# A change to a kernel

A Trainium2 kernel in raw Bass. Each change is traced through the code before it is run; then its result is given, and at the end why.

## The inputs

From the reference program:

~~~python
kernel_name = 'mk_cond_seq_d2_seqx_r8_f9d781'
~~~

The reference program's inputs, by name, type and shape:

~~~text
x: float32 [4, 256, 256]
pos_BxS: int32 [4, 256]
cond_2048: float32 [4, 256]
L0_cond_ln1_w: float32 [256]
L0_cond_ln1_tw: float32 [256, 256]
L0_cond_ln2_w: float32 [256]
L0_cond_ln2_tw: float32 [256, 256]
L0_cond_Wq: float32 [256, 256]
L0_cond_Wk: float32 [32, 256]
L0_cond_Wv: float32 [32, 256]
L0_cond_Wo: float32 [256, 256]
L0_cond_Wg: float32 [1024, 256]
L0_cond_Wu: float32 [1024, 256]
L0_cond_Wd: float32 [256, 1024]
L1_cond_W_ada: float32 [512, 256]
L1_cond_b_ada: float32 [512]
L1_cond_Wq: float32 [256, 256]
L1_cond_Wkd: float32 [64, 256]
L1_cond_Wku: float32 [64, 64]
L1_cond_Wvu: float32 [64, 64]
L1_cond_Wo: float32 [256, 256]
~~~

## The kernel

This version passes the check below. Parts that the changes do not touch are left out, as marked.

~~~python
from contextlib import ExitStack
import numpy as np
import concourse.bass as bass
from concourse import mybir
ALU = mybir.AluOpType
ACT = mybir.ActivationFunctionType
AX_X = mybir.AxisListType.X
F32 = mybir.dt.float32
F32R = mybir.dt.float32r
BF16 = mybir.dt.bfloat16
I32 = mybir.dt.int32
P = 128
B, S, C = 4, 256, 256
RING = 8
NT = B * S // P
HALVES = S // P
CF = C // P
# ... lines 18 to 20 left out
NI = INTER // P
EPS0 = 1e-6
H1, D1, G1 = 16, 16, 4
LATENT = 64
KV1 = G1 * D1
# ... lines 26 to 34 left out
KT1W = 128 + 165
KCOL = [0, 128, 128 + 37]
WIDE = 162
# ... lines 38 to 45 left out
def shape_constants():
# ... lines 47 to 51 left out
    rope_q = np.stack([table[h * P:(h + 1) * P] for h in range(HALVES)], axis=1)
    rope_k = np.stack([table[k] for k in KEYS], axis=1)
    for (q0, q1), keys in zip(QUERIES, KEYS):
        for q in range(q0, q1):
            assert all(masked(q, k) or k in keys for k in range(S))
    wide = (KEYS[1] + KEYS[2][KCOL[1] + 128 - KCOL[2]:])[:WIDE]
    mask = np.zeros((P, P + WIDE + S), np.float32)
    for p in range(P):
        mask[p, 0:P] = [masked(p, k) for k in KEYS[0]]
        mask[p, P:P + WIDE] = [masked(P + p, k) for k in wide]
        for (q0, q1), keys in zip(QUERIES, KEYS):
            mask[p, P + WIDE + q0:P + WIDE + q1] = [masked(q, keys[p]) for q in range(q0, q1)]
# ... lines 64 to 71 left out
def context_rows(layer):
    heads = [((2 * side + slot) * (2, 4)[layer] + k * (1, 2)[layer]) for side in range(2) for k in range(2) for slot in range(2)]
    width = (D0, 2 * D1)[layer]
    return np.concatenate([np.arange(width) + h * (D0, D1)[layer] for h in heads])
def build_two_blocks(nc, d, out):
    with ExitStack() as ctx:
        def sb(name, shape, dt=F32):
            return ctx.enter_context(nc.sbuf_tensor(name, shape, dt))
        def sem(name):
            return ctx.enter_context(nc.semaphore(name))
        bank = [ctx.enter_context(nc.psum_tensor(f"bank{i}", [P, 512], F32)) for i in range(8)]
# ... lines 83 to 85 left out
        mask_b = sb("mask_b", [P, P + WIDE + S], BF16)
        ones2 = sb("ones2", [P, D1])
        inv_freq = sb("inv_freq", [P, D0 // 2])
        rope_q1 = sb("rope_q1", [P, HALVES, 3, D1 // 2])
# ... lines 90 to 114 left out
        area = sb("area", [P, NI * B * S], F32R)
        kT = area[:, 0:B * S]
        k_parts = area[:, B * S:B * S + 2 * 4 * D0].rearrange("p (n c) -> p n c", n=2)
        qT = sb("qT", [P, B, H0, S], F32R)
        v0 = sb("v0", [P, NT, 2 * D0])
        neg_max = sb("neg_max", [P, 2, 2 * H1])
        max_parts = sb("max_parts", [P, 2, HALVES, 2 * H1], F32R)
        max_parts0 = max_parts[:, :, :, 0:2 * H0].rearrange("p n s (a h) -> p n s a h", a=2)
        max_parts1 = max_parts[:].rearrange("p n s (r a m) -> p n s m r a", r=2, a=2)
        max_rows = sb("max_rows", [2 * H1, 2, S], F32R)
        room = sb("room", [P, 8192])
        probs = room[:, 0:RING * 512].rearrange("p (n c) -> p n c", n=RING)
        sums_v = room[:, RING * 512:(RING + 2) * 512].rearrange("p (n c) -> p n c", n=2)
        early = room[:]
# ... lines 129 to 132 left out
        mask_f = early[:, 4 * CF * C:4 * CF * C + P + WIDE + S]
# ... lines 134 to 149 left out
        q0_parts = h_hi[:, :, 0:H0 * 3 * D0].rearrange("p n (h a c) -> p n h a c", h=H0, a=3)
        q1_parts = h_hi[:].rearrange("p n (h a c) -> p n h a c", h=H1, a=4)
        h_lo = sb("h_lo", [P, CF, B * S], F32R)
        mlp_room = sb("mlp_room", [P, 4 * 512])
        silu = mlp_room[:, 0:1024].rearrange("p (n c) -> p n c", n=2)
        prod = mlp_room[:, 1024:2048].rearrange("p (n c) -> p n c", n=2)
        stage = mlp_room[:, :].rearrange("p (n c) -> p n c", n=2)
        act_hi = qT[:].rearrange("p b h s -> p (b h s)").rearrange("p (j t) -> p j t", j=NI)
        act_lo = area[:].rearrange("p (j t) -> p j t", j=NI)
# ... lines 159 to 165 stand in the diff
        v1_rooms = [(mlp_room, i) for i in range(7)] + [(w_qkv[:].rearrange("p f o -> p (f o)"), i) for i in range(2)] + [(v1_more, i) for i in range(3)]
        v1 = [[v1_rooms[3 * b + c][0][:, v1_rooms[3 * b + c][1] * V1W:(v1_rooms[3 * b + c][1] + 1) * V1W] for c in range(3)] for b in range(B)]
        qT1 = qT[:, :, :, :]
        ld_cond = sem("ld_cond"); ld_x = [sem(f"ld_x{i}") for i in range(2)]; ld_xt = [sem(f"ld_xt{b}") for b in range(B)]; ld_tab = sem("ld_tab")
        ld_qkv = sem("ld_qkv"); ld_wo0 = sem("ld_wo0"); ld_mlp = [sem(f"ld_mlp{i}") for i in range(2)]
        ld_cond2 = sem("ld_cond2"); ld_l1 = sem("ld_l1"); ld_id = sem("ld_id"); stored = sem("stored")
        const_ready = sem("const_ready")
        split_w = sem("split_w")
        cond1_done = sem("cond1_done"); cond2_done = sem("cond2_done")
        s_ready = sem("s_ready")
        sumsq_done = sem("sumsq_done"); meansq_done = sem("meansq_done"); rstd_done = sem("rstd_done")
        prep = sem("prep")
        trig_done = sem("trig_done"); table_ready = sem("table_ready")
        hT_ready = sem("hT_ready"); qkv_done = sem("qkv_done"); v0_done = sem("v0_done")
        rope_mul = sem("rope_mul"); rope_add = sem("rope_add"); hi_done = sem("hi_done"); lo_done = sem("lo_done")
        qk_turned = sem("qk_turned"); qT_act = sem("qT_act"); qT_dve = sem("qT_dve"); kT_done = sem("kT_done")
        s_done = sem("s_done"); max_done = sem("max_done"); max_hi = sem("max_hi"); max_split = sem("max_split")
        mt_done = sem("mt_done"); mt_copied = sem("mt_copied"); m_rows = [sem(f"m_rows{i}") for i in range(2)]
        st_done = sem("st_done"); exp_done = sem("exp_done"); pv_done = sem("pv_done")
        recip_done = sem("recip_done"); ctx_done = sem("ctx_done"); ct_done = sem("ct_done"); ctxT_done = sem("ctxT_done")
        wo_done = sem("wo_done"); x1_done = sem("x1_done")
        xn_done = sem("xn_done"); xnT_done = sem("xnT_done"); hhi_done = sem("hhi_done"); hlo_done = sem("hlo_done")
        gate_done = sem("gate_done"); up_done = sem("up_done"); silu_done = sem("silu_done"); prod_done = sem("prod_done")
        acthi_done = sem("acthi_done"); actlo_done = sem("actlo_done"); down_done = sem("down_done"); x2_done = sem("x2_done")
        bn_done = sem("bn_done"); mv_done = sem("mv_done"); ln_done = sem("ln_done"); lnT_done = sem("lnT_done"); h1_done = sem("h1_done")
        c_done = sem("c_done"); cT_done = sem("cT_done"); kv_done = sem("kv_done"); v1_done = sem("v1_done"); kmul_done = sem("kmul_done")
# ... lines 192 to 198 stand in the diff
            return (0 if layer == 0 else B * S_UNITS[0]) + b * S_UNITS[layer] + u
        def st_unit(layer, b, i):
# ... lines 201 to 209 stand in the diff
        SLOTS = B * ST_UNITS
        PV_LAG = 2
        AT_TURN_MAX, AT_COPY_MAX = 4 - ST_UNITS, 5 - ST_UNITS
        AT_SUMS, AT_TOK, AT_NORM = (7, 11), (8, 12), (9, 13)
        AT_TURN, AT_CTXT, AT_OUT, AT_RESIDUAL, AT_SQUARES, AT_SECOND = 14, 15, 16, 17, 18, 19
        AT_COND2, AT_VECTORS = 21, 22
        AT_SCALE_XN, AT_TURN_XN, AT_H_HI, AT_H_LO = (23, 23, 28, 28), (24, 25, 29, 30), (25, 26, 30, 31), (26, 27, 31, 32)
        def ready(slot, slots):
            return [t for t, at in enumerate(slots) if at == slot]
        def due(slot, offset):
            b, rest = divmod(slot - offset, ST_UNITS)
            return [b] if rest == 0 and 0 <= b < B else []
        EARLY = ({5: 2, 6: 3, 7: 3}, {2: 2, 3: 2, 4: 3, 5: 3, 6: 2})
        FIRST = (1, 2)
        def early_units(layer, t):
            first = sum(n for at, n in EARLY[layer].items() if at < t)
            return range(first, first + EARLY[layer].get(t, 0))
        def score_units(layer, slot):
            per = S_UNITS[layer]
            upto = lambda n: min(B * per, (n + 13) * per // ST_UNITS, per + FIRST[layer] + 2 * (n + 1))
# ... lines 230 to 235 stand in the diff
        def _(sp):
            def load(dst, name, done, pat=None, **kw):
                src = d[name]
                sp.dma_start(dst, src.rearrange(pat, **kw) if pat else src).then_inc(done, 16)
            load(cond_t[:], "cond_t", ld_cond, "(f p) b -> p f b", p=P)
            load(ln_w[:], "ln_w", ld_cond)
            load(tw1, "tw1", ld_cond, "(f p) o -> p f o", p=P)
            for b in range(B):
                sp.dma_start(hT[:, :, b * S:(b + 1) * S], d["x_t"].rearrange("(f p) t -> p f t", p=P)[:, :, b * S:(b + 1) * S]).then_inc(ld_xt[b], 16)
# ... lines 245 to 256 left out
            for layer in range(2):
                for b in range(B):
# ... lines 259 to 263 left out
                    for par in range(2):
                        at = 64 * par + 3 * D1
                        sp.dma_start(qT1[at:at + 2, b, :, :].bitcast(F32),
                                     rows[H1 * par:H1 * par + H1, :]).then_inc(m_rows[b % 2], 16)
# ... lines 268 to 272 left out
        def _(pool):
            pool.memset(minus_half[:], -0.5).then_inc(const_ready, 1)
            pool.memset(v0[:, :, D0:2 * D0], 1.0).then_inc(const_ready, 1)
            def rstd0(i):
                pool.wait_ge(meansq_done, i + 1)
                pool.tensor_tensor(rstd[:, 0, 4 * i:4 * i + 4], meansq[:, 0, 4 * i:4 * i + 4], minus_half[:, 0:4], ALU.pow).then_inc(rstd_done, 1)
# ... lines 279 to 282 left out
            for i in range(2):
                pool.tensor_scalar(k_parts[:, i, 3 * D0:4 * D0].rearrange("p (a c) -> p a c", a=2),
                                   ones2[:, :].unsqueeze(1).broadcast_to([P, 2, D1]), 1.0, 1.0,
                                   ALU.mult, ALU.mult).then_inc(k_ones, 1)
# ... lines 287 to 312 left out
            def load_chunk(n):
                dst = stage[:, n % 2, :] if n < 2 * CF else stage[:, n % 2, :].rearrange("p (j o) -> p j o", o=C)
                pool.dma_start(dst, chunks[n][0]).then_inc(ld_mlp[n % 2], 16)
            def split_chunk(n):
                _, hi, lo = chunks[n]
                src = stage[:, n % 2, :] if n < 2 * CF else stage[:, n % 2, :].rearrange("p (j o) -> p j o", o=C)
                pool.wait_ge(ld_mlp[n % 2], 16 * (n // 2 + 1))
                pool.tensor_scalar(hi, src, 1.0, 1.0, ALU.mult, ALU.mult).then_inc(split_w, 1)
                pool.wait_ge(split_w, 2 * n + 1)
                pool.tensor_tensor(lo, src, hi, ALU.subtract).then_inc(split_w, 1)
# ... lines 323 to 329 left out
            for b in range(B):
                pool.wait_ge(meansq_done, 3 + b)
                pool.tensor_tensor(rstd[:, 1, 2 * b:2 * b + 2], meansq[:, 1, 2 * b:2 * b + 2], minus_half[:, 0:2], ALU.pow).then_inc(rstd_done, 1)
            def rstd1(t):
                pool.wait_ge(meansq_done, 3 + B + t)
                pool.tensor_tensor(rstd[:, 2, t:t + 1], meansq[:, 2, t:t + 1], minus_half[:, 0:1], ALU.pow).then_inc(rstd_done, 1)
            def around_v1(tiles):
                for tile in tiles:
                    pieces = tile[:, 0:4 * G1 * D1].rearrange("p (g a e) -> p g a e", g=G1, a=4)
                    pool.memset(pieces[:, :, 0:3:2, :], 0.0).then_inc(v1_filled, 1)
                    pool.memset(pieces[:, :, 3, :], 1.0).then_inc(v1_filled, 1)
                    pool.memset(tile[:, 4 * G1 * D1:], 0.0).then_inc(v1_filled, 1)
# ... lines 342 to 347 left out
            def q1_lo(t):
# ... lines 349 to 351 left out
                pool.tensor_tensor(q[:, :, 1, :], roped[:, n, 0:C].rearrange("p (h c) -> p h c", h=H1), q[:, :, 0, :], ALU.subtract).then_inc(q1lo, 1)
            v1_tiles = [tile for of_batch in v1 for tile in of_batch]
            around_v1(v1_tiles[9:])
            for t in range(3):
                rstd1(t)
            pool.wait_ge(up_done, 2 * NI)
            for i in range(2):
                pool.tensor_scalar(k1_parts[i][:, :, :, 3 * D1:4 * D1].rearrange("p m r e -> p (m r) e"),
# ... lines 360 to 371 stand in the diff
                    q1_lo(t - 1)
            q1_lo(NT - 1)
        @block.tensor
        def _(pe):
            def mm(o, l, r, start=True, stop=True):
                return pe.matmul(o, l, r, start=start, stop=stop, skip_group_check=True)
            pe.wait_ge(ld_cond, 48)
            for f in range(CF):
                for k in range(CF):
                    last = mm(bank[7][:, B * f:B * f + B], tw1[:, k, f * P:(f + 1) * P], cond_t[:, k, :], k == 0, k == CF - 1)
            last.then_inc(cond1_done, 1)
            def project0(t):
# ... lines 384 to 388 left out
                for k in range(CF):
                    last = mm(bank[n][:, 0:QK0 + D0], hT[:, k, t * P:(t + 1) * P], w_qkv[:, k, :], k == 0, k == CF - 1)
                last.then_inc(qkv_done, 1)
            def turn0(t):
                n = t % 2
                pe.wait_ge(lo_done, t + 1)
                if t == 0:
                    pe.wait_ge(const_ready, 3)
                    pe.wait_ge(k_ones, 2)
# ... lines 398 to 400 left out
                for h in range(H0):
                    parts = q0_parts[:, n, h].rearrange("p a c -> p (a c)")
                    last = mm(bank[2 + 2 * n + h // 4][0:3 * D0, (h % 4) * P:(h % 4 + 1) * P], parts, ident_r[:])
# ... lines 404 to 408 left out
                mm(bank[6][:, 0:P], k_parts[:, n, :], ident_r[:]).then_inc(qk_turned, 1)
            def scores(layer, b, u):
                unit = s_unit(layer, b, u)
                o = bank[BANK_S[unit % 2]]
                if u == 0 and layer == 0:
                    pe.wait_ge(qT_act, 2 * b + 2)
                    pe.wait_ge(qT_dve, 2 * b + 2)
                    pe.wait_ge(kT_done, 2 * b + 2)
                    if b == 0:
                        pe.wait_ge(rope_mul, NT)
                        pe.wait_ge(v0_done, NT)
# ... lines 420 to 427 stand in the diff
                        pe.wait_ge(v1_done, B)
                        pe.wait_ge(kmul_done, B)
                if unit >= 2 and not (layer == 1 and b == 0 and u < 2):
                    pe.wait_ge(max_done, unit - 1)
                if layer == 0:
                    half, pair = divmod(u, 4)
                    for j in range(2):
# ... lines 435 to 449 stand in the diff
                pe.wait_ge(max_split, n + 1)
                if layer == 0 and b == 0:
                    pe.wait_ge(s_ready, 2)
                elif b == 0:
                    pe.wait_ge(x1_done, B)
                    pe.wait_ge(q1mul, 6)
                else:
                    pe.wait_ge(mt_copied, n)
                    if n - 2 > 0:
                        pe.wait_ge(x1_done, layer * B + max(0, b - 2))
                for half in range(HALVES):
                    m = 2 * (H0, H1)[layer]
                    last = mm(bank[BANK_MISC][0:m, half * P:(half + 1) * P], max_parts[:, n % 2, half, 0:m], ident_r[:])
                last.then_inc(mt_done, 1)
            def scores_t(layer, b, i):
                unit = st_unit(layer, b, i)
                o = bank[BANK_ST[unit % 2]]
                if i == 0:
                    pe.wait_ge(m_rows[b % 2], rows_moved(turn(layer, b)))
                    if b == 0:
                        pe.wait_ge((qT_act, qT1_first)[layer], NT)
                        pe.wait_ge((qT_dve, qT1_second)[layer], NT)
# ... lines 472 to 479 stand in the diff
                if layer == 0:
                    pair, kh = 2 * side + slot, second
                    last = mm(o[:], kT[0:3 * D0 + 2, b * S + kh * P:b * S + (kh + 1) * P],
# ... lines 483 to 493 stand in the diff
                side, second, slot = i // 4, i // 2 % 2, i % 2
                if i == 0 and layer == 1 and b == 0:
                    pe.wait_ge(v1_filled, 3 * 3 * B)
                if i % 4 == 0:
                    if n:
                        pe.wait_ge(sums_copied, 2 * (n - 1) + side + 1)
                pe.wait_ge(exp_done, st_unit(layer, b, i) + 1)
                o = bank[BANK_PV[side]][64 * slot:64 * slot + 64, :].rearrange("p (s k q) -> p s k q", s=HALVES, k=2)
                p = probs[:, st_unit(layer, b, i) % RING, :].rearrange("p (k s q) -> p k s q", k=2, s=HALVES)
                if layer == 0:
                    mm(o, v0[:, 2 * b + second, :], p.rearrange("p k s q -> p s k q"), second == 0, second == 1).then_inc(pv_done, 1)
                    return
                g = 2 * side + slot
                for c, (q0, q1) in enumerate(QUERIES):
                    half = q0 // P
                    last = mm(o[:, half, :, q0 % P:q1 - half * P], v1[b][c][:, (4 * g + 1 - second) * D1:(4 * g + 5 - second) * D1],
                              p[:, :, half, q0 % P:q1 - half * P], second == 0 and c == 0, second == 1)
                last.then_inc(pv_done, 1)
            def turn_sums(layer, b, side):
                n = 2 * turn(layer, b) + side
                pe.wait_ge(sums_copied, n + 1)
# ... lines 515 to 520 left out
                last.then_inc(tok_done, 1)
            def turn_ctx(layer, b):
                n = turn(layer, b)
                pe.wait_ge(ctx_done, 2 * n + 2)
                for side in range(2):
                    for half in range(HALVES):
# ... lines 527 to 529 left out
            def out_proj(layer, b):
# ... lines 531 to 538 left out
                for half in range(HALVES):
                    for k in range(2):
                        last = mm(bank[BANK_MISC][:, half * C:(half + 1) * C], ctxT[:, k, half * P:(half + 1) * P], w[:, k, :], k == 0, k == 1)
# ... lines 542 to 555 left out
            def three(o, hi_l, lo_l, hi_r, lo_r, first, last):
                mm(o, hi_l, hi_r, first, False)
                mm(o, lo_l, hi_r, False, False)
                return mm(o, hi_l, lo_r, False, last)
            def gate_up(c, j):
                n = c * NI + j
                sl = slice(c * 512, (c + 1) * 512)
# ... lines 563 to 570 left out
                for g in range(2):
                    for k in range(CF):
                        js = slice(j * P, (j + 1) * P)
                        last = three(bank[2 * g + n % 2][:], w_gu_hi[:, g, k, js], w_gu_lo[:, g, k, js], h_hi[:, k, sl], h_lo[:, k, sl], k == 0, k == 1)
                    last.then_inc((gate_done, up_done)[g], 1)
            def down(t):
# ... lines 577 to 580 left out
                if t >= 2:
                    pe.wait_ge(x2_done, t - 1)
                ts = slice(t * P, (t + 1) * P)
# ... lines 584 to 586 left out
            def cond2():
                pe.wait_ge(ld_cond2, 32)
                pe.wait_ge(max_done, B * S_UNITS[0])
                for i, w in enumerate([(tw2, 0), (tw2, 1), (w_ada, 0), (w_ada, 1), (w_ada, 2), (w_ada, 3)]):
                    for k in range(CF):
                        last = mm(bank[BANK_S[0]][:, B * i:B * i + B], w[0][:, k, w[1] * P:(w[1] + 1) * P], cond_t[:, k, :], k == 0, k == CF - 1)
                last.then_inc(cond2_done, 1)
            def attention(layer):
                for b, u in score_units(layer, -1):
                    scores(layer, b, u)
                for slot in range(SLOTS + PV_LAG if layer == 0 else SLOTS + AT_OUT - ST_UNITS + 1):
                    if slot < SLOTS:
                        scores_t(layer, *divmod(slot, ST_UNITS))
                    for b, u in score_units(layer, slot):
                        scores(layer, b, u)
                    if slot % 2 == 1:
                        for unit in (slot - PV_LAG - 1, slot - PV_LAG):
                            if 0 <= unit < SLOTS:
                                pv(layer, *divmod(unit, ST_UNITS))
# ... lines 606 to 654 left out
            def latent(c):
                pe.wait_ge(h1_done, 8 * (c + 1))
                if c == 0:
                    pe.wait_ge(silu_done, 2 * NI)
                for k in range(CF):
                    last = mm(bank[(0, 6)[c]][0:LATENT, :], w_kd[:, k, :], hT[:, k, c * 512:(c + 1) * 512], k == 0, k == 1)
                last.then_inc(c_done, 1)
            def keys_values(b):
                pe.wait_ge(cT_done, 5 * (2 * (b // 2) + 2))
                if b:
                    pe.wait_ge(kmul_done, b)
                    pe.wait_ge(v1_done, b)
                else:
                    pe.wait_ge(silu_done, 2 * NI)
                for c in range(3):
                    last = mm(bank[1][:, c * P:(c + 1) * P], cT[:, b, c, :], w_kv)
                last.then_inc(kv_done, 1)
            def turn_k1(b, c):
                pe.wait_ge(klo_done, b + 1)
                n = 3 * b + c
                if n == 0:
# ... lines 676 to 682 stand in the diff
                last.then_inc(k1_turned, 1)
            def project_q1(t):
                pe.wait_ge(h1_done, 2 * t + 2)
                if t == 0:
                    pe.wait_ge(cT_done, 10)
                if t == 1:
                    pe.wait_ge(h1_done, 2 * NT)
                if t == 2:
                    pe.wait_ge(cT_done, 20)
                if t >= 3:
                    pe.wait_ge(q1mul, t - 1 if t < NT - 1 else t)
                for k in range(CF):
                    last = mm(bank[BANK_Q1[t]][:, 0:C], hT[:, k, t * P:(t + 1) * P], w_q1[:, k, :], k == 0, k == 1)
                last.then_inc(q1_done, 1)
            def turn_q1(t):
                pe.wait_ge(q1lo, t + 1)
                if t == 0:
                    pe.wait_ge(x2_done, NT)
                for hb in range(2):
                    if t:
                        pe.wait_ge((qT1_first, qT1_second)[hb], t)
                    for j in range(4):
                        pair = 4 * hb + j
                        parts = q1_parts[:, t % 2, 2 * pair:2 * pair + 2].rearrange("p h a c -> p (h a c)")
                        last = mm(bank[4 + hb][:, j * P:(j + 1) * P], parts, ident_r[:])
# ... lines 708 to 719 left out
            latent(0)
            down(6)
            turn_ln(4)
            keys_values(0)
            down(7)
            keys_values(1)
            turn_ln(5)
            turn_k1(0, 0)
            turn_k1(0, 1)
            turn_ln(6)
# ... lines 730 to 737 stand in the diff
            turn_k1(1, 2)
            for t in range(NT):
# ... lines 740 to 752 stand in the diff
                    turn_max(1, 0)
            attention(1)
        @block.scalar
        def _(act):
            act.dma_start(pos_i[:], d["pos"]).then_inc(ld_tab, 16)
            act.dma_start(inv_freq[:], d["c_inv_freq"]).then_inc(ld_tab, 16)
            for i in range(2):
                act.dma_start(x[:, 4 * i:4 * i + 4, :], d["x"].rearrange("b (h p) f -> p (b h) f", p=P)[:, 4 * i:4 * i + 4, :]).then_inc(ld_x[i], 16)
# ... lines 761 to 772 left out
            def hi0(t):
# ... lines 774 to 777 left out
                act.activation(q0_parts[:, n, :, 0:3:2, :], roped[:, n, 0:H0 * D0].rearrange("p (h c) -> p h c", h=H0)
                               .unsqueeze(2).broadcast_to([P, H0, 2, D0]), ACT.Copy)
                act.activation(k_parts[:, n, 0:2 * D0].rearrange("p (a c) -> p a c", a=2),
                               roped[:, n, H0 * D0:QK0].unsqueeze(1).broadcast_to([P, 2, D0]), ACT.Copy).then_inc(hi_done, 1)
            def value0(t):
                act.wait_ge(rope_mul, t + 1)
                if t % 4 == 0:
                    act.wait_ge(rstd_done, 1 + t // 4)
                act.activation(v0[:, t, 0:D0], bank[t % 2][:, QK0:QK0 + D0], ACT.Copy, scale=rstd[:, 0, t:t + 1]).then_inc(v0_done, 1)
            def qT0(t):
                act.wait_ge(qk_turned, 3 * t + 1)
                act.activation(qT[0:3 * D0, t // 2, 0:4, (t % 2) * P:(t % 2 + 1) * P],
                               bank[2 + 2 * (t % 2)][0:3 * D0, :].rearrange("p (h c) -> p h c", h=4), ACT.Copy).then_inc(qT_act, 1)
                act.wait_ge(qk_turned, 3 * t + 3)
                act.activation(kT[:, t * P:(t + 1) * P], bank[6][:, 0:P], ACT.Copy).then_inc(kT_done, 1)
# ... lines 793 to 809 left out
            def copy_sums(layer, b, side):
                n = 2 * turn(layer, b) + side
                act.wait_ge(pv_done, st_unit(layer, b, 4 * side + 3) + 1)
                if n >= 2:
                    act.wait_ge(tok_done, n - 1)
                act.activation(sums_v[:, side, :], bank[BANK_PV[side]][:], ACT.Copy).then_inc(sums_copied, 1)
            def copy_ctxT(layer, b):
# ... lines 817 to 820 left out
                act.activation(ctxT[:].rearrange("p k q -> p (k q)"), bank[BANK_CT][:], ACT.Copy).then_inc(ctxT_done, 1)
# ... lines 822 to 826 left out
            def h_hi_part(t):
# ... lines 828 to 830 left out
                for k in range(CF):
                    last = act.activation(h_hi[:, k, t * P:(t + 1) * P], bank[BANK_XN[t]][:, k * P:(k + 1) * P], ACT.Copy,
# ... lines 833 to 840 left out
            def act_hi_part(c, j):
                n = c * NI + j
                act.wait_ge(prod_done, n + 1)
                act.activation(act_hi[:, j, c * 512:(c + 1) * 512], prod[:, n % 2, :], ACT.Copy).then_inc(acthi_done, 1)
            def attention(layer):
                for slot in range(SLOTS + (AT_SUMS[1], AT_CTXT)[layer] - ST_UNITS + 1):
                    if slot < SLOTS:
                        exp(layer, *divmod(slot, ST_UNITS))
# ... lines 849 to 876 left out
            for n in range(6, 2 * NI):
                silu_part(*divmod(n, NI))
                act_hi_part(*divmod(n - 1, NI))
# ... lines 880 to 885 left out
            def latent_copies(c):
                act.wait_ge(c_done, c + 1)
                src = bank[(0, 6)[c]][0:LATENT, :].rearrange("p (b s) -> p b s", b=2)
                dst = cT[:, 2 * c:2 * c + 2, :, :]
                for (tile, at, keys) in ((0, 0, slice(0, 128)), (1, 0, slice(0, 65, 64)), (1, 2, slice(96, 222)),
                                         (2, 0, slice(131, 256)), (2, 125, slice(0, 129, 64))):
                    width = len(range(keys.start, keys.stop, keys.step or 1))
                    act.activation(dst[:, :, tile, at:at + width], src[:, :, keys], ACT.Copy).then_inc(cT_done, 2)
            def values1(b):
                act.wait_ge(kv_done, b + 1)
                if b == 0:
                    act.wait_ge(actlo_done, 2 * NI)
                for c in range(3):
                    last = act.activation(v1[b][c][:, 0:4 * G1 * D1].rearrange("p (g a e) -> p g a e", g=G1, a=4)[:, :, 1, :], bank[1][:, c * P + KV1:(c + 1) * P].rearrange("p (g e) -> p g e", g=G1), ACT.Copy)
                last.then_inc(v1_done, 1)
            def k1_hi(b):
                act.wait_ge(kadd_done, b + 1)
                if b >= 2:
                    act.wait_ge(k1_turned, 3 * (b - 1))
                src = roped_k.rearrange("p c (g e) -> p (c g) e", g=G1).unsqueeze(2).broadcast_to([P, 3 * G1, 2, D1])
                act.activation(k1_parts[b % 2][:, :, :, 0:D1], src, ACT.Copy)
                act.activation(k1_parts[b % 2][:, :, :, D1:2 * D1], src, ACT.Copy).then_inc(khi_done, 1)
            def q1_hi(t):
# ... lines 909 to 913 left out
                    act.wait_ge(up_done, 2 * NI)
                act.activation(q1_parts[:, n, :, 0:3:2, :], roped[:, n, 0:C].rearrange("p (h c) -> p h c", h=H1)
                               .unsqueeze(2).broadcast_to([P, H1, 2, D1]), ACT.Copy).then_inc(q1hi, 1)
            def qT1_copy(t):
                act.wait_ge(q1_turned, 2 * t + 1)
                act.activation(qT1[:, t // 2, 0:4, (t % 2) * P:(t % 2 + 1) * P],
                               bank[4][:].rearrange("p (h c) -> p h c", h=4), ACT.Copy).then_inc(qT1_first, 1)
                if t >= VECTOR_COPIES:
# ... lines 922 to 931 stand in the diff
            h1_part(4)
            values1(0)
# ... lines 934 to 958 stand in the diff
            steps = [0]
            def step(ins):
                ins.then_inc(prep, 1)
                steps[0] += 1
                dve.wait_ge(prep, steps[0])
            dve.wait_ge(ld_tab, 32)
            step(dve.tensor_copy(pos_f[:], pos_i[:]))
            step(dve.tensor_tensor(ang, pos_f[:].unsqueeze(2).broadcast_to([P, NT, D0 // 2]),
                                   inv_freq[:].unsqueeze(1).broadcast_to([P, NT, D0 // 2]), ALU.mult))
# ... lines 968 to 990 left out
            def tables(i):
                ts = slice(4 * i, 4 * i + 4)
                dve.wait_ge(rstd_done, 1 + i)
# ... lines 994 to 1018 left out
                                bank[3 + 2 * (t % 2)][0:3 * D0, :].rearrange("p (h c) -> p h c", h=4)).then_inc(qT_dve, 1)
            def row_max(layer, b, u):
                unit = s_unit(layer, b, u)
                n = turn(layer, b)
                dve.wait_ge(s_done, unit + 1)
                o = bank[BANK_S[unit % 2]]
                if u == 0 and n >= 2:
                    dve.wait_ge(max_split, n - 1)
                if layer == 0:
# ... lines 1028 to 1039 stand in the diff
                h = (H0, H1)[layer]
                dve.wait_ge(max_done, s_unit(layer, b, S_UNITS[layer] - 1) + 1)
                if n >= 2:
                    dve.wait_ge(mt_done, n - 1)
                if layer == 0:
                    src = neg_max[:, n % 2, 0:2 * h].rearrange("p (s h) -> p s h", s=HALVES)
                    hi, lo = max_parts0[:, n % 2, :, 0], max_parts0[:, n % 2, :, 1]
                else:
                    src = neg_max[:, n % 2, 0:2 * h].rearrange("p (s m r) -> p s m r", s=HALVES, r=2)
                    hi, lo = max_parts1[:, n % 2, :, :, :, 0], max_parts1[:, n % 2, :, :, :, 1]
                dve.tensor_copy(hi, src).then_inc(max_hi, 1)
                dve.wait_ge(max_hi, n + 1)
                dve.tensor_tensor(lo, src, hi, ALU.subtract).then_inc(max_split, 1)
            def copy_max(layer, b):
                n = turn(layer, b)
                h = (H0, H1)[layer]
# ... lines 1056 to 1059 left out
            def normalise(layer, b, side):
                n = 2 * turn(layer, b) + side
                dve.wait_ge(tok_done, n + 1)
# ... lines 1063 to 1066 left out
                dst = ctxs[:, side, :].rearrange("p (g r e) -> p g r e", g=8, e=D1)
                if layer == 0:
                    r = r[:, :, 0:1]
                    src = part[:, :, 2:3, 0]
                else:
                    src = part[:, :, 2:4, 0]
                dve.reciprocal(r, src).then_inc(recip_done, 1)
                dve.wait_ge(recip_done, n + 1)
                if layer == 0:
                    dve.tensor_tensor(dst.rearrange("p g r e -> p g (r e)"), part[:, :, 0:2, :].rearrange("p g r e -> p g (r e)"),
                                      r.broadcast_to([P, 8, D0]), ALU.mult).then_inc(ctx_done, 1)
                else:
                    dve.tensor_tensor(dst, part[:, :, 0:2, :], r.unsqueeze(3).broadcast_to([P, 8, 2, D1]), ALU.mult).then_inc(ctx_done, 1)
# ... lines 1080 to 1090 left out
            def scale_xn(t):
                dve.wait_ge(rstd_done, 2 + t // 2 + 1)
# ... lines 1093 to 1095 left out
            def h_lo_part(t):
                dve.wait_ge(hhi_done, t + 1)
                sl = slice(t * P, (t + 1) * P)
# ... lines 1099 to 1110 left out
            def act_lo_part(c, j):
                n = c * NI + j
                dve.wait_ge(acthi_done, n + 1)
                sl = slice(c * 512, (c + 1) * 512)
                dve.tensor_tensor(act_lo[:, j, sl], prod[:, n % 2, :], act_hi[:, j, sl], ALU.subtract).then_inc(actlo_done, 1)
            def residual2(t):
                dve.wait_ge(down_done, t + 1)
                dve.tensor_tensor(x[:, t, :], bank[4 + t % 2][:, 0:C], x[:, t, :], ALU.add).then_inc(x2_done, 1)
# ... lines 1119 to 1188 left out
            def layer_norm(t):
                dve.wait_ge(x2_done, t + 1)
# ... lines 1191 to 1195 left out
            def scale_ln(t):
                dve.wait_ge(rstd_done, 2 + B + t + 1)
# ... lines 1198 to 1211 left out
            def rope_k(b):
# ... lines 1213 to 1216 left out
                for c in range(3):
                    kc = k[:, c, :]
                    dve.tensor_tensor(rope_kc[:, c, :].rearrange("p (m e) -> p m e", e=D1 // 2), kc.rearrange("p (m e) -> p m e", e=D1 // 2),
                                      rope_k1[:, c, 0:1, :].broadcast_to([P, 2 * G1, D1 // 2]), ALU.mult)
                    last = dve.tensor_tensor(rope_ks[:, c, :].rearrange("p (m a e) -> p m a e", a=2, e=D1 // 2),
                                             kc.rearrange("p (m a e) -> p m a e", a=2, e=D1 // 2)[:, :, ::-1, :],
                                             rope_k1[:, c, 1:3, :].unsqueeze(1).broadcast_to([P, G1, 2, D1 // 2]), ALU.mult)
                last.then_inc(kmul_done, 1)
                dve.wait_ge(kmul_done, b + 1)
                if b:
                    dve.wait_ge(klo_done, b)
                    dve.wait_ge(khi_done, b)
                dve.tensor_tensor(roped_k, rope_kc, rope_ks, ALU.add).then_inc(kadd_done, 1)
            def k1_lo(b):
                dve.wait_ge(khi_done, b + 1)
                src = roped_k.rearrange("p c (g e) -> p (c g) e", g=G1).unsqueeze(2).broadcast_to([P, 3 * G1, 2, D1])
                dst = k1_parts[b % 2]
# ... lines 1234 to 1242 stand in the diff
                if t >= 2:
                    dve.wait_ge(q1add, t - 1)
                q = bank[BANK_Q1[t]][:, 0:C]
                dve.tensor_tensor(rope_c[:, n, 0:C].rearrange("p (m c) -> p m c", c=D1 // 2), q.rearrange("p (m c) -> p m c", c=D1 // 2),
                                  rope_q1[:, n, 0:1, :].broadcast_to([P, 2 * H1, D1 // 2]), ALU.mult)
                dve.tensor_tensor(rope_s[:, n, 0:C].rearrange("p (m a c) -> p m a c", a=2, c=D1 // 2),
                                  q.rearrange("p (m a c) -> p m a c", a=2, c=D1 // 2)[:, :, ::-1, :],
                                  rope_q1[:, n, 1:3, :].unsqueeze(1).broadcast_to([P, H1, 2, D1 // 2]), ALU.mult).then_inc(q1mul, 1)
            def qT1_copy(t):
# ... lines 1252 to 1254 left out
                dve.tensor_copy(qT1[:, t // 2, 4:8, (t % 2) * P:(t % 2 + 1) * P],
# ... lines 1256 to 1266 left out
            layer_norm(6)
            scale_ln(5)
            dve.wait_ge(ld_l1, 96)
            rope_k(0)
            k1_lo(0)
            residual2(7)
            layer_norm(7)
            scale_ln(6)
# ... lines 1275 to 1302 stand in the diff
                    split_max(1, 0)
            attention(1)
TRIG_BEFORE = 4
PREP_ARG = 11
def kernel(**inputs):
    import numpy as _np
    import concourse.bacc as _bacc
    from concourse import mybir as _mybir
# ... lines 1311 to 1339 left out
~~~

## The check

Each version is built for the chip and then run in the instruction-level simulator with its race detector on. The run must end, and the outputs must be finite and agree with the reference within bounds. A version can fail by a data race, a semaphore race, a deadlock, NaN or inf, wrong values, a read of memory that it has not written, or a refusal by the build. The simulator fills memory that was never written with NaN and refuses most reads of bytes that still belong to an earlier tile. The race detector takes semaphore waits and drains, with what follows from them, as order. Queue order serves between TensorE's matmuls and transposes, except in the row-tile case below; on another engine it does not order a compute instruction's write after an earlier compute instruction's read, whatever the distance. It also counts as data races, when nothing orders them, two engines on one PSUM bank and 32-partition quadrant, reads included; two matmuls from different row tiles of one tiling mode into one bank and quadrant; and two Pool instructions in which different Q7 cores both read or both write the same 16 partitions, the cores being counted from each operand's start partition. A wait on an engine's compute instruction covers its earlier compute instructions. Most reads of SBUF or PSUM bytes last written under another tensor's name are refused, padding included.

## Change 1, to the kernel above

~~~diff
--- before.py
+++ after.py
@@ -159,7 +159,8 @@
         cT = early[0:LATENT, 0:B * 3 * P].rearrange("p (b c k) -> p b c k", b=B, c=3)
         gu_rooms = [w[:].rearrange("p g f o -> p (g f o)") for w in (w_gu_hi, w_gu_lo)]
         kt1_end = 2 * G1 * KT1W
-        kT1 = [gu_rooms[b // 2][:, (b % 2) * G1 * KT1W:(b % 2 + 1) * G1 * KT1W].rearrange("p (g k) -> p g k", g=G1) for b in range(B)]
+        kT1 = [room[:, at:at + kt1_end].rearrange("p (g r k) -> p g r k", g=G1, r=2)
+               for room, at in ((gu_rooms[0], 0), (gu_rooms[1], 0), (area, 0), (area, kt1_end))]
         k1_parts = [room[:, kt1_end:kt1_end + 3 * G1 * 2 * 4 * D1].rearrange("p (m r e) -> p m r e", m=3 * G1, r=2) for room in gu_rooms]
         V1W = (4 * G1 + 1) * D1
         v1_more = sb("v1_more", [P, 3 * V1W])
@@ -192,7 +193,7 @@
         kadd_done = sem("kadd_done"); khi_done = sem("khi_done"); klo_done = sem("klo_done"); k1_turned = sem("k1_turned"); kT1_act = sem("kT1_act"); kT1_dve = sem("kT1_dve")
         q1_done = sem("q1_done"); q1mul = sem("q1mul"); q1add = sem("q1add"); q1hi = sem("q1hi"); q1lo = sem("q1lo")
         q1_turned = sem("q1_turned"); qT1_first = sem("qT1_first"); qT1_second = sem("qT1_second")
-        k_ones = sem("k_ones"); v1_filled = sem("v1_filled"); sums_copied = sem("sums_copied"); tok_done = sem("tok_done")
+        k_ones = sem("k_ones"); v1_filled = sem("v1_filled"); k_zeros = sem("k_zeros"); sums_copied = sem("sums_copied"); tok_done = sem("tok_done")
         S_UNITS = [8, 12]
         ST_UNITS = 8
         def s_unit(layer, b, u):
@@ -201,9 +202,6 @@
             return layer * B * ST_UNITS + b * ST_UNITS + i
         def turn(layer, b):
             return layer * B + b
-        def kT1_copied(n):
-            b, c = divmod(n, 3)
-            return (kT1_act, b + 1) if c == 1 else (kT1_dve, 2 * b + 1 + c // 2)
         def rows_moved(n):
             return 16 * (n // 2 + 1) if n < B else 16 * (B // 2 + 2 * ((n - B) // 2 + 1))
         BANK_S, BANK_ST, BANK_PV, BANK_CT, BANK_MISC = (0, 1), (2, 3), (4, 5), 6, 7
@@ -230,6 +228,7 @@
             return [divmod(g, per) for g in range(upto(slot - 1) if slot >= 0 else per, upto(slot))]
         BANK_XN = (0, 1, 0, 1, 6, 7, 6, 7)
         VECTOR_COPIES = 2
+        K_COPIES = [(6, 7), (8, 9), (10, 11)] + [()] * 5
         BANK_Q1 = (0, 7, 6, 7, 6, 7, 6, 6)
         block = ctx.enter_context(nc.Block())
         @block.sync
@@ -360,12 +359,26 @@
                                    ones2[:, :].unsqueeze(1).broadcast_to([P, 2 * 3 * G1, D1]), 1.0, 1.0,
                                    ALU.mult, ALU.mult).then_inc(k_ones, 1)
                 pool.memset(q1_parts[:, i, :, 3, :].bitcast(F32), 0.0).then_inc(k_ones, 1)
+            def zero_rows(b):
+                for r in range(2):
+                    if b or r:
+                        pool.wait_ge(k_zeros, 2 * b + r)
+                    pool.memset(kT1[b][64 * (1 - r):64 * (2 - r), :, r, :].bitcast(F32), 0.0).then_inc(k_zeros, 1)
+            pool.wait_ge(k_ones, 6)
+            zero_rows(0)
+            zero_rows(1)
+            pool.wait_ge(k_zeros, 4)
             pool.wait_ge(actlo_done, 2 * NI)
             for t in range(3, 6):
                 rstd1(t)
                 around_v1(v1_tiles[3 * (t - 3):3 * (t - 2)])
             rstd1(6)
             rstd1(7)
+            pool.wait_ge(x2_done, NT)
+            pool.wait_ge(rstd_done, 2 + B + NT)
+            zero_rows(2)
+            zero_rows(3)
+            pool.wait_ge(k_zeros, 8)
             for t in range(NT):
                 q1_sum(t)
                 if t:
@@ -420,8 +433,9 @@
                 if u == 0 and layer == 1:
                     pe.wait_ge(qT1_first, 2 * b + 2)
                     pe.wait_ge(qT1_second, 2 * b + 2)
-                    pe.wait_ge(kT1_act, b + 1)
-                    pe.wait_ge(kT1_dve, 2 * b + 2)
+                    pe.wait_ge(kT1_act, 3 * b + 3)
+                    pe.wait_ge(kT1_dve, 3 * b + 3)
+                    pe.wait_ge(k_zeros, 2 * b + 2)
                     if b == 0:
                         pe.wait_ge(const_ready, 5)
                         pe.wait_ge(q1mul, 1)
@@ -435,15 +449,15 @@
                         last = mm(o[:, j * S:(j + 1) * S], qT[0:3 * D0, b, 2 * pair + j, half * P:(half + 1) * P],
                                   kT[0:3 * D0, b * S:(b + 1) * S])
                 else:
-                    r = slice(64 * (u % 2), 64 * (u % 2) + 3 * D1)
                     if u < 4:
-                        pair0, count, q0, kc, width, mc = 4 * (u // 2), 4, 0, 0, P, 0
+                        pairs, q0, kc, width, mc = (2 * u, 2 * u + 1), 0, 0, P, 0
                     else:
-                        pair0, count, q0, kc, width, mc = 2 * ((u - 4) // 2), 2, P, KCOL[1], WIDE, P
+                        pairs, q0, kc, width, mc = (u - 4,), P, KCOL[1], WIDE, P
+                    count = 2 * len(pairs)
                     og = o[:].rearrange("p (j c) -> p j c", j=count)[:, :, 0:width]
                     mm(og, ident_b[:], mask_b[:, mc:mc + width].unsqueeze(1).broadcast_to([P, count, width]), True, False)
-                    for j in range(count):
-                        last = mm(og[:, j, :], qT1[r, b, pair0 + j, q0:q0 + P], kT1[b][r, (pair0 + j) // 2, kc:kc + width], False, True)
+                    for n, pair in enumerate(pairs):
+                        last = mm(og[:, 2 * n:2 * n + 2, :], qT1[:, b, pair, q0:q0 + P], kT1[b][:, pair // 2, :, kc:kc + width], False, True)
                 last.then_inc(s_done, 1)
             def turn_max(layer, b):
                 n = turn(layer, b)
@@ -472,8 +486,8 @@
                         if layer == 0:
                             pe.wait_ge(kT_done, NT)
                         else:
-                            pe.wait_ge(kT1_act, B)
-                            pe.wait_ge(kT1_dve, 2 * B)
+                            pe.wait_ge(kT1_act, 3 * B)
+                            pe.wait_ge(kT1_dve, 3 * B)
                 if unit >= 2 and not (layer == 1 and b == 0 and i < 2):
                     pe.wait_ge(exp_done, unit - 1)
                 side, second, slot = i // 4, i // 2 % 2, i % 2
@@ -483,11 +497,10 @@
                               qT[0:3 * D0 + 2, b, 2 * pair:2 * pair + 2, :])
                 else:
                     g, par = 2 * side + slot, second
-                    r = slice(64 * par, 64 * par + 3 * D1 + 2)
                     og = o[:].rearrange("p (j q) -> p j q", j=2)
                     mm(og, ident_b[:], mask_b[:, P + WIDE:].unsqueeze(1).broadcast_to([P, 2, S]), True, False)
                     for (q0, q1), kc in zip(QUERIES, KCOL):
-                        last = mm(og[:, :, q0:q1], kT1[b][r, g, kc:kc + P], qT1[r, b, 2 * g:2 * g + 2, q0:q1], False, True)
+                        last = mm(og[:, :, q0:q1], kT1[b][:, g, par, kc:kc + P], qT1[:, b, 2 * g:2 * g + 2, q0:q1], False, True)
                 last.then_inc(st_done, 1)
             def pv(layer, b, i):
                 n = turn(layer, b)
@@ -676,7 +689,8 @@
                     pe.wait_ge(k_ones, 4 + 2)
                     pe.wait_ge(prod_done, 2 * NI)
                 if n >= 2:
-                    pe.wait_ge(*kT1_copied(n - 2))
+                    pe.wait_ge(kT1_act, n - 1)
+                    pe.wait_ge(kT1_dve, n - 1)
                 for g in range(G1):
                     parts = k1_parts[b % 2][:, c * G1 + g].rearrange("p r e -> p (r e)")
                     last = mm(bank[2 + n % 2][:, g * P:(g + 1) * P], parts, ident_r[:])
@@ -730,8 +744,8 @@
             project_q1(0)
             turn_k1(0, 2)
             turn_ln(7)
+            latent(1)
             project_q1(1)
-            latent(1)
             turn_k1(1, 0)
             turn_k1(1, 1)
             keys_values(2)
@@ -740,13 +754,16 @@
                 if t + 2 < NT:
                     project_q1(t + 2)
                 turn_q1(t)
-                if t in (0, 2):
-                    turn_k1(2 + t // 2, 0)
-                    turn_k1(2 + t // 2, 1)
-                if t in (1, 3):
-                    turn_k1(2 + t // 2, 2)
+                if t == 0:
+                    keys_values(3)
+                    turn_k1(2, 0)
+                    turn_k1(2, 1)
                 if t == 1:
-                    keys_values(3)
+                    turn_k1(2, 2)
+                    turn_k1(3, 0)
+                if t == 2:
+                    turn_k1(3, 1)
+                    turn_k1(3, 2)
                 for u in early_units(1, t):
                     scores(1, 0, u)
                 if t == 6:
@@ -922,10 +939,11 @@
                     act.wait_ge(q1_turned, 2 * t + 2)
                     act.activation(qT1[:, t // 2, 4:8, (t % 2) * P:(t % 2 + 1) * P],
                                    bank[5][:].rearrange("p (h c) -> p h c", h=4), ACT.Copy).then_inc(qT1_second, 1)
-            def kT1_copy(b):
-                act.wait_ge(k1_turned, 3 * b + 2)
-                act.activation(kT1[b][:, :, KCOL[1]:KCOL[1] + P], bank[2 + (3 * b + 1) % 2][:].rearrange("p (g k) -> p g k", g=G1),
-                               ACT.Copy).then_inc(kT1_act, 1)
+            def kT1_copy(b, c):
+                act.wait_ge(k1_turned, 3 * b + c + 1)
+                src = bank[2 + (3 * b + c) % 2][0:64, :].rearrange("p (g k) -> p g k", g=G1)
+                at = KCOL[1] + P - KCOL[2] if c == 2 else 0
+                act.activation(kT1[b][0:64, :, 0, KCOL[c] + at:KCOL[c] + P], src[:, :, at:P], ACT.Copy).then_inc(kT1_act, 1)
             for t in range(4):
                 h1_part(t)
             latent_copies(0)
@@ -934,25 +952,30 @@
             k1_hi(0)
             values1(1)
             h1_part(5)
-            kT1_copy(0)
+            kT1_copy(0, 0)
+            kT1_copy(0, 1)
             h1_part(6)
             k1_hi(1)
+            kT1_copy(0, 2)
             h1_part(7)
             latent_copies(1)
             q1_hi(0)
-            kT1_copy(1)
+            kT1_copy(1, 0)
+            kT1_copy(1, 1)
             values1(2)
+            kT1_copy(1, 2)
+            k1_hi(2)
             q1_hi(1)
-            k1_hi(2)
             for t in range(NT):
                 qT1_copy(t)
+                if t == 0:
+                    values1(3)
                 if t + 2 < NT:
                     q1_hi(t + 2)
-                if t in (0, 2):
-                    kT1_copy(2 + t // 2)
-                if t == 1:
-                    values1(3)
+                if t == 0:
                     k1_hi(3)
+                for n in K_COPIES[t]:
+                    kT1_copy(*divmod(n, 3))
             attention(1)
         @block.vector
         def _(dve):
@@ -1028,12 +1051,11 @@
                     half, pair = divmod(u, 4)
                     dst, src = neg_max[:, n % 2, half * H0 + 2 * pair:half * H0 + 2 * pair + 2], o[:].rearrange("p (j c) -> p j c", j=2)
                 else:
-                    pairs = neg_max[:, n % 2, :].rearrange("p (a n r) -> p a n r", a=HALVES, r=2)[:, :, :, u % 2]
                     if u < 4:
-                        dst, src = pairs[:, 0, 4 * (u // 2):4 * (u // 2) + 4], o[:].rearrange("p (j c) -> p j c", j=4)
+                        dst, src = neg_max[:, n % 2, 4 * u:4 * u + 4], o[:].rearrange("p (j c) -> p j c", j=4)
                     else:
-                        v = (u - 4) // 2
-                        dst, src = pairs[:, 1, 2 * v:2 * v + 2], o[:].rearrange("p (j c) -> p j c", j=2)[:, :, 0:WIDE]
+                        dst = neg_max[:, n % 2, H1 + 2 * (u - 4):H1 + 2 * (u - 4) + 2]
+                        src = o[:].rearrange("p (j c) -> p j c", j=2)[:, :, 0:WIDE]
                 dve.tensor_reduce(dst, src, AX_X, ALU.max, negate=True).then_inc(max_done, 1)
             def split_max(layer, b):
                 n = turn(layer, b)
@@ -1234,9 +1256,9 @@
                 dve.tensor_tensor(dst[:, :, :, 2 * D1:3 * D1], src, dst[:, :, :, 0:D1], ALU.subtract).then_inc(klo_done, 1)
             def kT1_copy(b, c):
                 dve.wait_ge(k1_turned, 3 * b + c + 1)
-                src = bank[2 + (3 * b + c) % 2][:].rearrange("p (g k) -> p g k", g=G1)
+                src = bank[2 + (3 * b + c) % 2][64:P, :].rearrange("p (g k) -> p g k", g=G1)
                 at = KCOL[1] + P - KCOL[2] if c == 2 else 0
-                dve.tensor_copy(kT1[b][:, :, KCOL[c] + at:KCOL[c] + P], src[:, :, at:P]).then_inc(kT1_dve, 1)
+                dve.tensor_copy(kT1[b][64:P, :, 1, KCOL[c] + at:KCOL[c] + P], src[:, :, at:P]).then_inc(kT1_dve, 1)
             def rope_q(t):
                 n = t % 2
                 dve.wait_ge(q1_done, t + 1)
@@ -1275,28 +1297,28 @@
             kT1_copy(0, 0)
             rope_k(1)
             scale_ln(7)
+            kT1_copy(0, 1)
+            k1_lo(1)
             kT1_copy(0, 2)
-            k1_lo(1)
             rope_q(0)
+            kT1_copy(1, 0)
+            kT1_copy(1, 1)
             rope_q(1)
-            kT1_copy(1, 0)
             kT1_copy(1, 2)
             rope_k(2)
             k1_lo(2)
             for t in range(NT):
                 if t + 2 < NT:
                     rope_q(t + 2)
-                if t == 2:
+                if t == 1:
                     k1_lo(3)
                 if t == NT - 1:
                     copy_max(1, 0)
                 qT1_copy(t)
-                if t in (0, 2):
-                    kT1_copy(2 + t // 2, 0)
-                if t in (1, 3):
-                    kT1_copy(2 + t // 2, 2)
-                if t == 1:
+                if t == 0:
                     rope_k(3)
+                for n in K_COPIES[t]:
+                    kT1_copy(*divmod(n, 3))
                 for u in early_units(1, t):
                     row_max(1, 0, u)
                 if t == 6:
~~~

### Trace

1. Hunks in order.
 - kT1: four views `[p, g, r, k]`, in `gu_rooms[0]`, `gu_rooms[1]`, and `area` at 0 and at `kt1_end`.
 - New semaphore `k_zeros`; `kT1_copied` removed; `K_COPIES` added.
 - Pool: `zero_rows(0..3)` with waits.
 - PE `scores`: waits 3b+3 and `k_zeros`; full 128-row matmuls, one per head pair. `scores_t`: waits 3*B, full rows. `turn_k1`: two waits of n - 1.
 - PE order: `latent(1)` before `project_q1(1)`; `keys_values(3)` and `turn_k1` for batches 2 and 3 earlier.
 - ACT: `kT1_copy(b, c)` on rows 0-63, r=0. DVE: rows 64-127, r=1. Both orders change.
 - `row_max`: `neg_max` indices.

2. Space. `kt1_end` = 2*4*293 = 2344 words. `qT` holds B*H0*S = 8192 words with H0 = 8 (two groups of four heads are copied), and its view as `(j t)` with t = 1024 gives NI = 8. So `area` has 8192 words and the last view ends at 4688. In `gu_rooms`, `k1_parts` still starts at 2344 and takes 1536 more, ending at 3880, with 2*2*1024 = 4096 available. No overlap. Other users of `area` in lines left out cannot be judged.

3. Is every byte of kT1 written before it is read? `zero_rows(b)`: r=0 clears rows 64-127, r=1 clears rows 0-63. ACT writes rows 0-63 of r=0, DVE rows 64-127 of r=1. Columns: c=0 gives 0-127, c=1 gives 128-255, c=2 with `at` = 128+128-165 = 91 gives 256-292. All 293 columns are covered, and the writers are disjoint. The names are the same for writing and reading (`w_gu_*`, `area`).

4. Are the waits in `scores` enough? For b=0: `kT1_act` and `kT1_dve` at 3, `k_zeros` at 2. For b=3: 12, 12 and 8. Each engine copies n = 0, 1, ..., 11 in order, each with one increment, and Pool gives two per batch in order. Counts match. `scores_t` asks 3*B = 12; its zeros follow from scores through the row maxima, whose DMA is waited for by `m_rows`.

5. Do full-row products change the values? Rows 48-63 and 112-127 of `qT1` come from `q1_parts[:, i, :, 3, :]`, memset to 0.0; the same rows of K come from `ones2`. Before the max rows arrive their product is 0. In `scores_t` rows 48-49 (or 112-113) carry the two max parts and the other rows are zero. The other head's half meets the zeros of kT1, and finite times zero is zero. So r=0 gives head 2*pair and r=1 head 2*pair+1.

6. Does the max-row DMA now race with `scores`, which reads rows 48-49? The DMA for b follows the turned rows, which follow `max_split`, which waits for `max_done` of all units of b, each after `s_done`. The visible links `max_done` and `max_split` put the DMA's data after those scores; the SP wait itself is among lines left out, but its data come from `max_rows` of that batch.

7. Shapes in `scores`. u<4: pairs (2u, 2u+1), count 4, width 128, each output 2x128. u=11: pair 7, count 2, width 162, 324 columns within one bank. The mask matmul starts the bank and covers the same columns. `pair // 2` is at most 3. Mask columns for WIDE are unchanged.

8. `row_max`. The flat index is half*16 + 2*pair + r. u=3: 12..15. u=4: 16..17. u=11: 30..31. `split_max` views it as (s m r), which agrees.

9. PSUM. ACT and DVE now read one bank 2+n%2 together, on partitions 0-63 and 64-127. The Trainium skill's PSUM page says that different quadrants of one bank may be accessed at once. `turn_k1` n rewrites that bank after both counts reach n - 1, that is copies 0..n-2. n=2 needs 1; n=11 needs 10. Correct.

10. Pool core races: a memset from partition 64 is served by other cores than a full one. `pool.wait_ge(k_ones, 6)`: 2 early plus 4 here, and a wait covers earlier instructions. Between the four memsets stand waits 1, 2, 3, then `k_zeros` 4. Before `zero_rows(2)`: `rstd_done` 2+4+8 = 14 covers `rstd1(7)` and the fills before it; then waits 4, 5, 6, 7 and finally 8 before `q1_sum(0)`. All neighbours are separated.

11. Are the old contents dead? `gu_rooms`: `pool.wait_ge(up_done, 2 * NI)` stands above, so the gate and up matmuls are complete. `area`: `x2_done` NT means each `residual2` saw `down_done`, so `act_lo` is read out. ACT and DVE copies come after `k1_turned` from turns that follow `down(7)` on PE, whose matmuls complete in order.

12. Can the new order deadlock? Up to the loop:
 - PE `turn_k1(0, 2)` needs copy 0 from both: ACT has it after `h1_part(5)`, DVE after `scale_ln(6)`. ACT `k1_hi(1)` needs `rope_k(1)`, next on DVE.
 - DVE `k1_lo(1)` needs `k1_hi(1)`, after `h1_part(6)`, whose turn precedes on PE.
 - `latent(1)` needs `h1_done` 16; ACT's `kT1_copy(0, 2)` before `h1_part(7)` needs `k1_turned` 3, issued before `turn_ln(7)`.
 - `turn_k1(1, 2)` needs copy 3; ACT first does `q1_hi(0)`, which needs Pool's `q1_sum(0)`, behind `x2_done` 8 and `rstd1(7)`, both already reachable, and `rope_q(0)`, before `kT1_copy(1, 0)` on DVE.
 - ACT `values1(2)` needs `kv_done` 3, before `turn_k1(1, 2)` on PE.

13. The loop. t=0: PE `turn_q1(0)`, `keys_values(3)` (`kmul_done` 3, `v1_done` 3 met), `turn_k1(2, 0)` and `(2, 1)` (n=6, 7 need 5, 6 copies, made before the loop). ACT: `values1(3)`, `q1_hi(2)` through `rope_q(2)`, `k1_hi(3)` after DVE's `rope_k(3)`, copies 6, 7. t=1: `project_q1(3)` lets `rope_q(3)` go, then `k1_lo(3)`; `turn_k1(3, 0)` gets `klo_done` 4 and 8 copies. Copies 8, 9 follow, so t=2 turns n=10, 11 with 9 and 10 copies. `k1_hi(3)` waits `k1_turned` 6, met before the loop. `K_COPIES` has eight entries. No cycle is visible.

14. Bank 1 at `keys_values(3)` is read by ACT `values1(3)` and DVE `rope_k(3)`. The first lines of `rope_k` are left out; a wait there on `v1_done` would be met, as `values1(3)` waits only on `kv_done`. `latent(1)` in bank 6 is before `project_q1(2)`, which waits `cT_done` 20.

15. Weighing: no fault stands on the printed lines. The riskiest new access is Pool's zeroing of `area`, closed by `pool.wait_ge(x2_done, NT)`; next is the pair of readers on one bank, closed by the partition halves. The remaining doubt is an unseen user of `area`. The forecast is that the version will pass.

Verdict before the run: it passes the check (chance of passing: 82 in 100).

### Result

The version passed the check.

## Why change 1 passed

A near version failed with a data race:

~~~text
RaceCondition: Serialization hazard (Pool instruction with Q7 core 4 writing SBUF partitions 64-79 then Pool instruction with Q7 core 0 writing SBUF partitions 64-79): the earlier instruction is Pool instruction #76 and engine Pool is only synchronized with Pool instructions through #70 when the current instruction issues; two Q7 cores both reading, or both writing, the same 16 SBUF partitions at the same time can corrupt data and hang the Pool engine (seen on trn2 hardware). Make the Pool engine wait for the earlier instruction's completion before it issues the current one.
Earlier instruction:
[cut]
~~~

From that version to this one:

~~~diff
--- before.py
+++ after.py
@@ -362,7 +362,11 @@
             def zero_rows(b):
                 for r in range(2):
+                    if b or r:
+                        pool.wait_ge(k_zeros, 2 * b + r)
                     pool.memset(kT1[b][64 * (1 - r):64 * (2 - r), :, r, :].bitcast(F32), 0.0).then_inc(k_zeros, 1)
+            pool.wait_ge(k_ones, 6)
             zero_rows(0)
             zero_rows(1)
+            pool.wait_ge(k_zeros, 4)
             pool.wait_ge(actlo_done, 2 * NI)
             for t in range(3, 6):
@@ -372,6 +376,8 @@
             rstd1(7)
             pool.wait_ge(x2_done, NT)
+            pool.wait_ge(rstd_done, 2 + B + NT)
             zero_rows(2)
             zero_rows(3)
+            pool.wait_ge(k_zeros, 8)
             for t in range(NT):
                 q1_sum(t)
~~~

The place most likely to break is Pool's new `zero_rows`. Its memsets alternate between start partition 64 (`r = 0`) and start partition 0 (`r = 1`), while the neighbouring Pool instructions start at 0 over all partitions. In a Pool compute instruction the Q7 cores are counted from the operand's start partition, so partitions 64-79 belong to core 0 in a memset that starts at 64 and to core 4 in one that starts at 0. Pool's queue does not hold one core back for another; the Trainium skill's GPSIMD page says that consecutive Pool instructions are no barrier between cores.

The near version lacked the waits. Its message names core 4, then core 0, both writing partitions 64-79, with Pool synchronized only through #70 when the later instruction issues. That is a full-height write followed by a memset from partition 64. Likely the pair is the last of the k_ones fills and the first memset of `zero_rows(0)`, but the message text that would name them is cut.

`pool.wait_ge(k_ones, 6)` covers that entry, `pool.wait_ge(k_zeros, 2 * b + r)` each memset after the first, `pool.wait_ge(k_zeros, 4)` and `pool.wait_ge(k_zeros, 8)` the exits, and `pool.wait_ge(rstd_done, 2 + B + NT)` the second entry. The rule comes from the check and the message.

The trace in hindsight. Step 10 decided it: it asks about cores counted from another start partition and closes each neighbour with a wait. Recounted: `k_ones` 2 + 4 = 6, `rstd_done` 2 + 4 + 8 = 14, `k_zeros` 4 and 8 all hold. Step 15 ranks another access first, "Pool's zeroing of `area`, closed by `pool.wait_ge(x2_done, NT)`"; the near version had that same wait and still failed, so the core order was the riskier place.

Step 3's column 91, step 8's indices and step 9's counts recompute correctly. Step 1 is false in one detail: the turns of batch 2 stay at t = 0, 0 and 1 and `turn_k1(3, 1)` stays at t = 2; only `keys_values(3)` (t = 1 to 0), `turn_k1(3, 0)` (t = 2 to 1) and `turn_k1(3, 2)` (t = 3 to 2) come earlier. Step 13 traces the new order correctly, so the verdict does not rest on that detail. 

Steps 2, 6, 12 and 14 rested partly on left-out lines: other users of `area`, the SP wait, parts of `q1_hi` and `rope_k`. The simulator pass settles these doubts for the check; nothing here was run on a chip.

To carry over. When a change adds Pool instructions whose operands start at another partition than their Pool neighbours, count the Q7 cores from each start and look for a wait on completion before, between and after them.
